# A change to a kernel

A Trainium2 kernel in Tile. Each change is traced through the code before it is run; then its result is given, and at the end why.

## The kernel

This version passes the check below. Lines that stand in the diff are not repeated here, as marked.

~~~python
from contextlib import ExitStack
import concourse.bass as bass
import concourse.tile as tile
from concourse import mybir
# ... lines 5 to 10 stand in the diff
ALU = mybir.AluOpType
AX = mybir.AxisListType
LN_EPS = 1e-5
TOPK = 4
ROUTE_SCALE = 2.5
@with_exitstack
def kernel_body(
    ctx: ExitStack,
    tc: tile.TileContext,
    x: bass.AP,
    WsT: bass.AP,
    bs: bass.AP,
    WiT: bass.AP,
    bi: bass.AP,
    WoT: bass.AP,
    bo: bass.AP,
    WgT: bass.AP,
    bg: bass.AP,
    ln_w: bass.AP,
    ln_b: bass.AP,
    AT: bass.AP,
    gwT: bass.AP,
    gb: bass.AP,
    w13T: bass.AP,
    w2T: bass.AP,
    w13sT: bass.AP,
    w2sT: bass.AP,
    out: bass.AP,
):
    nc = tc.nc
    B, S, D = x.shape
    N = AT.shape[0]
    E = gwT.shape[1]
    I = w2T.shape[1]
    P = 128
    NC = D // P
    NG = 4
    J = B * S // (NG * P)
# ... lines 49 to 60 stand in the diff
    const = ctx.enter_context(tc.tile_pool(name="const", bufs=1))
    keep = ctx.enter_context(tc.tile_pool(name="keep", bufs=4))
    work = ctx.enter_context(tc.tile_pool(name="work", bufs=2))
    small = ctx.enter_context(tc.tile_pool(name="small", bufs=1))
    ps_gu = ctx.enter_context(tc.tile_pool(name="ps_gu", bufs=2, space=bass.MemoryType.PSUM))
    ps_y = ctx.enter_context(tc.tile_pool(name="ps_y", bufs=2, space=bass.MemoryType.PSUM))
    ps_t = ctx.enter_context(tc.tile_pool(name="ps_t", bufs=3, space=bass.MemoryType.PSUM))
    ps_r = ctx.enter_context(tc.tile_pool(name="ps_r", bufs=1, space=bass.MemoryType.PSUM))
    dram = ctx.enter_context(tc.tile_pool(name="dram", bufs=1, space=bass.MemoryType.DRAM))
    def quarter(t, g):
        half = S // 2
# ... lines 72 to 78 stand in the diff
    nc.scalar.activation(warm, warm, AF.Silu)
    xn = {0: load_x(0, keep, "xn")}
    lnw = const.tile([P, NC, 1], F32, name="lnw")
    nc.scalar.dma_start(out=lnw, in_=ln_w.rearrange("(c p) o -> p c o", p=P))
    lnb = const.tile([P, NC, 1], F32, name="lnb")
    nc.scalar.dma_start(out=lnb, in_=ln_b.rearrange("(c p) o -> p c o", p=P))
    raw = const.tile([P, NC, CAT], F32, name="raw")
    nc.scalar.dma_start(out=raw[:, :, 0:D], in_=WgT.rearrange("(c p) e -> p c e", p=P))
    nc.scalar.dma_start(out=raw[:, :, D : D + E], in_=gwT.rearrange("(c p) e -> p c e", p=P))
    nc.scalar.dma_start(out=raw[:, :, D + E : CAT], in_=WsT.rearrange("(c p) n -> p c n", p=P))
    wiw = const.tile([P, NC, N], F32, name="wiw")
    nc.scalar.dma_start(out=wiw, in_=WiT.rearrange("(c p) n -> p c n", p=P))
    brow = const.tile([1, D + 2 * N], F32, name="brow")
    nc.scalar.dma_start(out=brow[:, 0:D], in_=bg)
    nc.scalar.dma_start(out=brow[:, D : D + N], in_=bs)
    nc.scalar.dma_start(out=brow[:, D + N : D + 2 * N], in_=bi)
    gbb = const.tile([P, E], F32, name="gbb")
    nc.scalar.dma_start(out=gbb, in_=gb.broadcast_to([P, E]))
    xn[1] = load_x(1, keep, "xn")
    w13s = const.tile([P, NC, 2 * I], F32, name="w13s")
    nc.scalar.dma_start(out=w13s, in_=w13sT.rearrange("(c p) f -> p c f", p=P))
    w2s = const.tile([P, D], F32, name="w2s")
    nc.scalar.dma_start(out=w2s, in_=w2sT)
    w13 = const.tile([P, E, NC, 2 * I], F32, name="w13")
    w2 = const.tile([P, E, D], F32, name="w2")
    a_bd = const.tile([P, P], F32, name="a_bd")
    nc.gpsimd.memset(a_bd, 0.0)
    wob = const.tile([P, D], F32, name="wob")
    for g in range(NG):
        nc.scalar.dma_start(out=a_bd[32 * g : 32 * g + N, 32 * g : 32 * g + N], in_=AT)
        nc.scalar.dma_start(out=wob[32 * g : 32 * g + N, :], in_=WoT)
        nc.scalar.dma_start(out=wob[32 * g + ONE : 32 * g + ONE + 1, :], in_=bo)
    for e in range(0, E, 4):
        for c in range(NC):
            nc.sync.dma_start(
                out=w13[:, e : e + 4, c, :],
                in_=w13T[e : e + 4, c * P : (c + 1) * P, :].rearrange("e p f -> p e f"),
            )
        nc.sync.dma_start(
            out=w2[:, e : e + 4, :], in_=w2T[e : e + 4].rearrange("e p f -> p e f")
        )
    ident = const.tile([P, P], F32, name="ident")
    make_identity(nc, ident)
    ones = const.tile([P, P], F32, name="ones")
    nc.gpsimd.memset(ones, 1.0)
    neg_half = const.tile([P, J], F32, name="neg_half")
    nc.gpsimd.memset(neg_half, -0.5)
    iota_i = const.tile([P, E], I32, name="iota_i")
    nc.gpsimd.iota(iota_i, pattern=[[1, E]], base=0, channel_multiplier=0)
    iota = const.tile([P, 1, E], F32, name="iota")
    nc.vector.tensor_copy(iota[:, 0, :], iota_i)
# ... lines 130 to 140 stand in the diff
    iota_p = const.tile([P, 1], F32, name="iota_p")
# ... lines 142 to 150 stand in the diff
    nc.vector.tensor_add(raw[:, :, D + E : CAT], raw[:, :, D + E : CAT], wiw)
    nc.vector.tensor_add(brow[:, D : D + N], brow[:, D : D + N], brow[:, D + N : D + 2 * N])
    wcat = const.tile([P, NC, CAT], F32, name="wcat")
    for c in range(NC):
        nc.vector.tensor_scalar_mul(wcat[:, c, 0:D], raw[:, c, 0:D], lnw[:, c, :])
        nc.vector.tensor_copy(wcat[:, c, D : D + E], raw[:, c, D : D + E])
        nc.vector.tensor_scalar_mul(wcat[:, c, D + E : CAT], raw[:, c, D + E : CAT], lnw[:, c, :])
    lnb_r = const.tile([P, NC, P], F32, name="lnb_r")
    for c in range(NC):
        nc.vector.tensor_scalar_mul(lnb_r[:, c, :], ones, lnb[:, c, :])
    bcat = const.tile([P, D + N], F32, name="bcat")
    pb = ps_t.tile([P, 512], F32, tag="xt", name="pb")
    for lo, w, at in ((0, D, 0), (D + E, N, D)):
        for c in range(NC):
            nc.tensor.matmul(
                pb[:, at : at + w], lhsT=lnb_r[:, c, :], rhs=raw[:, c, lo : lo + w],
                start=(c == 0), stop=False,
            )
        nc.tensor.matmul(
            pb[:, at : at + w], lhsT=ones[0:1, :], rhs=brow[:, at : at + w], start=False, stop=True
        )
    nc.vector.tensor_copy(bcat, pb[:, 0 : D + N])
    gate, hhs, sc = {}, {}, {}
    def prepare(g):
        st = small.tile([P, J, 6], F32, tag="st", name=f"st_{g}")
        mv = small.tile([P, J, 2], F32, tag="mv", name=f"mv_{g}")
        v2 = small.tile([P, J], F32, tag="v2", name=f"v2_{g}")
        rs = small.tile([P, J], F32, tag="rs", name=f"rs_{g}")
        rs2 = small.tile([P, J], F32, tag="rs2", name=f"rs2_{g}")
        for j in range(J):
            nc.vector.bn_stats(st[:, j, :], xn[g][:, j, :])
            nc.vector.bn_aggr(mv[:, j, :], st[:, j, :])
        nc.vector.tensor_scalar_add(v2, mv[:, :, 1], LN_EPS)
        nc.gpsimd.tensor_tensor(rs, v2, neg_half, ALU.pow)
        nc.vector.tensor_mul(v2, rs, rs)
        nc.vector.tensor_mul(v2, v2, mv[:, :, 1])
        nc.vector.tensor_scalar_add(v2, v2, LN_EPS)
        nc.gpsimd.tensor_tensor(rs2, v2, neg_half, ALU.pow)
        gate[g] = keep.tile([P, J, D], F32, tag="gate", name=f"gate_{g}")
        sm = small.tile([P, J, E + N], F32, tag="sm", name=f"sm_{g}")
        for j in range(J):
            nc.vector.tensor_scalar(
                xn[g][:, j, :], xn[g][:, j, :], mv[:, j, 0:1], rs[:, j : j + 1],
                ALU.subtract, ALU.mult,
# ... lines 195 to 201 stand in the diff
            for c in range(NC):
                for j in (jj, jj + 1):
                    nc.tensor.transpose(
                        pt[:, c * T + (j - jj) * P : c * T + (j - jj + 1) * P],
                        xn[g][:, j, c * P : (c + 1) * P],
                        ident,
                    )
            xnT = work.tile([P, NC, T], F32, tag="xnT", name=f"xnT_{g}_{jj}", bufs=3)
            nc.scalar.copy(xnT, pt.rearrange("p (c t) -> p c t", c=NC))
            for j in (jj, jj + 1):
                pc = ps_y.tile([P, 512], F32, tag="y", name=f"pc_{g}_{j}")
                for c in range(NC):
                    nc.tensor.matmul(
                        pc[:, 0:CAT], lhsT=xnT[:, c, (j - jj) * P : (j - jj + 1) * P],
                        rhs=wcat[:, c, :], start=(c == 0), stop=(c == NC - 1),
                    )
                nc.vector.scalar_tensor_tensor(
                    gate[g][:, j, :], pc[:, 0:D], rs2[:, j : j + 1], bcat[:, 0:D],
                    ALU.mult, ALU.add,
                )
                nc.scalar.copy(sm[:, j, :], pc[:, D:CAT])
            gu = ps_gu.tile([P, 2, T], F32, tag="gu", name=f"gus_{g}_{jj}")
            for i in range(2):
                for c in range(NC):
                    nc.tensor.matmul(
                        gu[:, i, :], lhsT=w13s[:, c, i * I : (i + 1) * I], rhs=xnT[:, c, :],
                        start=(c == 0), stop=(c == NC - 1),
                    )
            hh = hhs[g][:, jj * P : (jj + 2) * P]
            nc.scalar.activation(hh, gu[:, 0, :], AF.Silu)
            nc.vector.tensor_mul(hh, gu[:, 1, :], hh)
# ... lines 233 to 241 stand in the diff
        nc.vector.tensor_mul(us, sm[:, :, E : E + N], rs2.unsqueeze(2).broadcast_to([P, J, N]))
        nc.vector.tensor_add(
            u_tok[:, :, g, 0:N], us,
# ... lines 245 to 277 stand in the diff
        nc.tensor.matmul(pr[:, 0:E], lhsT=before, rhs=rows, start=True, stop=True)
        nc.tensor.matmul(pr[:, E : 2 * E], lhsT=ones, rhs=rows, start=True, stop=True)
        ci = small.tile([P, E], I32, tag="ci", name=f"ci_{h}")
        nc.vector.tensor_scalar_add(ci, pr[:, E : 2 * E], float(P - 1))
        nc.vector.tensor_single_scalar(ci, ci, P.bit_length() - 1, op=ALU.logical_shift_right)
        nt = small.tile([P, E], F32, tag="nt", name=f"nt_{h}")
        nc.vector.tensor_copy(nt, ci)
        end = small.tile([P, 1, E], F32, tag="end", name=f"end_{h}")
        nc.vector.tensor_tensor_scan(end[:, 0, :], ones[:, 0:E], nt, 0.0, ALU.mult, ALU.add)
        off = small.tile([P, E, 1], F32, tag="off", name=f"off_{h}")
        nc.vector.tensor_sub(off[:, :, 0], end[:, 0, :], nt)
        nc.vector.scalar_tensor_tensor(
# ... lines 290 to 354 stand in the diff
        )
# ... lines 356 to 372 stand in the diff
    end1 = const.tile([P, CH], F32, name="end1")
    miss = const.tile([P, 1], F32, name="miss")
    n_miss = const.tile([1, 1], I32, name="n_miss")
    per = P // CH
    def at(t, s):
        return t[:, s % J, s // J :: per]
    def gather_u():
        for jj in range(0, J, 4):
            pu = ps_t.tile([P, 512], F32, tag="xt", name=f"pu_{jj}")
            for j in range(jj, jj + 4):
                nc.tensor.transpose(
                    pu[:, (j - jj) * P : (j - jj + 1) * P],
                    U[:, j, :],
                    ident,
                )
            nc.vector.tensor_copy(U[:, jj : jj + 4, :], pu.rearrange("p (j t) -> p j t", j=4))
    def run(first):
        for s in range(L):
            if first and s == 0:
                nc.scalar.activation(at(H, 0), at(U, 0), AF.Tanh)
                continue
            pr = ps_r.tile([P, CH], F32, tag="rec", name="pr")
            nc.tensor.matmul(
                pr, lhsT=a_bd, rhs=(h_in if s == 0 else at(H, s - 1)), start=True, stop=True
            )
            hs = small.tile([P, CH], F32, tag="hs", name="hs", bufs=2)
            nc.vector.tensor_add(hs, pr, at(U, s))
            nc.scalar.activation(at(H, s), hs, AF.Tanh)
            if s % 4 == 3:
                yield
    def hand_on():
        end = at(H, L - 1)
        nc.vector.tensor_copy(h_in[:, 1:CH], end[:, 0 : CH - 1])
        for g in (1, 3):
            nc.vector.tensor_copy(
                h_in[32 * g : 32 * (g + 1), 0:1], end[32 * (g - 1) : 32 * g, CH - 1 : CH]
            )
    def recurrence():
        gather_u()
        nc.gpsimd.memset(h_in, 0.0)
        yield
        yield from run(True)
        hand_on()
        nc.vector.tensor_copy(end1, at(H, L - 1))
        yield from run(False)
        ne = small.tile([P, CH], F32, tag="ne", name="ne")
        nc.vector.tensor_tensor(ne, end1, at(H, L - 1), ALU.not_equal)
        nc.vector.tensor_reduce(miss, ne, AX.X, ALU.add)
        pn = ps_r.tile([P, CH], F32, tag="rec", name="pn")
        nc.tensor.matmul(pn[0:1, 0:1], lhsT=miss, rhs=ones[:, 0:1], start=True, stop=True)
        nc.vector.tensor_copy(n_miss, pn[0:1, 0:1])
    def general():
        r = nc.values_load(
            n_miss[0:1, 0:1], min_val=0, max_val=P * CH,
            skip_runtime_bounds_check_because="a count of P * CH comparisons",
        )
# ... lines 429 to 443 stand in the diff
                )
                for i in range(n):
                    eid[t + i] = got[i]
            xr = work.tile([P, 2, D], F32, tag="xrow", name=f"xrow_{h}_{t}", bufs=3)
            for i in range(2):
                nc.gpsimd.indirect_dma_start(
                    out=xr[:, i, :], out_offset=None, in_=xs[h],
                    in_offset=bass.IndirectOffsetOnAxis(
                        ap=rows_in[h][:, t + i : t + i + 1], axis=0
                    ),
                )
            pt = ps_t.tile([P, NC, 2, P], F32, tag="xt", name=f"xt_{h}_{t}")
            for c in range(NC):
                for i in range(2):
                    nc.tensor.transpose(pt[:, c, i, :], xr[:, i, c * P : (c + 1) * P], ident)
            xT[t] = work.tile([P, NC, 2, P], F32, tag="xT", name=f"xT_{h}_{t}")
            nc.scalar.copy(xT[t], pt)
        def first(t):
            gu = ps_gu.tile([P, 2, 2 * I], F32, tag="gu", name=f"gu_{h}_{t}")
            for i in range(2):
                for c in range(NC):
                    nc.tensor.matmul(
                        gu[:, i, :], lhsT=xT[t][:, c, i, :],
                        rhs=w13[:, bass.ds(eid[t + i], 1), c, :],
                        start=(c == 0), stop=(c == NC - 1),
                    )
            hh = work.tile([P, 2, I], F32, tag="hh", name=f"hh_{h}_{t}")
            nc.scalar.activation(hh, gu[:, :, 0:I], AF.Silu)
            nc.vector.tensor_mul(hh, gu[:, :, I : 2 * I], hh)
            hid[t] = hh
        def turn(t):
            ph = ps_t.tile([P, 2, P], F32, tag="xt", name=f"ph_{h}_{t}")
            for i in range(2):
                nc.tensor.transpose(ph[:, i, :], hid[t][:, i, :], ident)
            hid[t] = work.tile([P, 2, P], F32, tag="hT", name=f"hT_{h}_{t}")
            nc.vector.tensor_copy(hid[t], ph)
        def second(t):
            y = ps_y.tile([P, 2, D], F32, tag="y", name=f"y_{h}_{t}")
            for i in range(2):
                nc.tensor.matmul(
                    y[:, i, :], lhsT=hid[t][:, i, :], rhs=w2[:, bass.ds(eid[t + i], 1), :],
                    start=True, stop=True,
                )
            yr = work.tile([P, 2, D], F32, tag="yrow", name=f"yrow_{h}_{t}")
            nc.vector.tensor_copy(yr, y)
            for i in range(2):
                ins = nc.gpsimd.indirect_dma_start(
                    out=ys[h],
                    out_offset=bass.IndirectOffsetOnAxis(
                        ap=rows_out[h][:, t + i : t + i + 1], axis=0
                    ),
                    in_=yr[:, i, :], in_offset=None,
                )
# ... lines 497 to 521 stand in the diff
                nc.tensor.matmul(
                    po[:, b, :], lhsT=H[32 * g : 32 * g + ONE + 1, j + b, :],
                    rhs=wob[32 * g : 32 * g + ONE + 1, :], start=True, stop=True,
                )
            o = gate[g][:, j : j + 2, :]
            nc.vector.scalar_tensor_tensor(o, o, 1.0, po, ALU.add, ALU.mult)
            nc.vector.scalar_tensor_tensor(
                o, o, 0.5, xm, ALU.mult, ALU.add
            )
            py = ps_y.tile([P, 2, D], F32, tag="y", name=f"ysh_{g}_{j}")
            for b in range(2):
                nc.tensor.matmul(
                    py[:, b, :], lhsT=hhs[g][:, (j + b) * P : (j + b + 1) * P], rhs=w2s,
                    start=True, stop=True,
                )
# ... lines 537 to 549 stand in the diff
                        ins.ins, sins.name,
                        mybir.DependencyInfo(
                            mybir.DependencyClass.Sync, mybir.DependencyReason.DATA
                        ),
                        reason="all results of the half are scattered",
                    )
                for k in range(TOPK):
                    nc.vector.scalar_tensor_tensor(
                        yt[:, b, :], y4[:, k, :], wk[h][:, jt, k : k + 1], yt[:, b, :],
                        ALU.mult, ALU.add,
                    )
            nc.scalar.activation(yt, yt, AF.Silu)
            nc.vector.tensor_mul(yt, o, yt)
            nc.vector.tensor_add(xr, yt, xr)
# ... lines 564 to 596 stand in the diff
    import concourse.bacc as _bacc
    import concourse.tile as _tile
    from concourse import mybir as _mybir
    from concourse.bass_utils import run_bass_kernel_spmd as _run
    def arr(name):
        return _np.asarray(inputs[name])
    laid = {
        "x": arr("L0_attn_x"),
        "WsT": arr("L0_attn_Ws").T,
        "bs": arr("L0_attn_bs")[None, :],
        "WiT": arr("L0_attn_Wi").T,
        "bi": arr("L0_attn_bi")[None, :],
        "WoT": arr("L0_attn_Wo").T,
        "bo": arr("L0_attn_bo")[None, :],
        "WgT": arr("L0_attn_Wg").T,
        "bg": arr("L0_attn_bg")[None, :],
        "ln_w": arr("L0_attn_ln_w")[:, None],
        "ln_b": arr("L0_attn_ln_b")[:, None],
        "AT": arr("L0_attn_A").T,
        "gwT": arr("L0_ffn_gate_w").T,
        "gb": arr("L0_ffn_gate_b")[None, :],
        "w13T": arr("L0_ffn_w13").transpose(0, 2, 1),
        "w2T": arr("L0_ffn_w2").transpose(0, 2, 1),
        "w13sT": arr("L0_ffn_w13_s").T,
        "w2sT": arr("L0_ffn_w2_s").T,
    }
    nc = _bacc.Bacc("TRN2", target_bir_lowering=False, num_devices=1)
    arrays, args = {}, []
    for name, v in laid.items():
        a = _np.ascontiguousarray(v)
        arrays[f"in_{name}_dram"] = a
        args.append(nc.dram_tensor(f"in_{name}_dram", a.shape, _mybir.dt.from_np(a.dtype), kind="ExternalInput").ap())
    for i, (shape, dtype) in enumerate(_OUTS):
        dt = _mybir.dt.from_np(_np.dtype(dtype))
        args.append(nc.dram_tensor(f"out_{i}_dram", shape, dt, kind="ExternalOutput").ap())
    with _tile.TileContext(nc) as tc:
        kernel_body(tc, *args)
    r = _run(nc, [arrays], core_ids=[0])
    got = tuple(r.results[0][f"out_{i}_dram"] for i in range(len(_OUTS)))
    return got[0]
~~~

## The check

Each version is built for the chip and then run in the instruction-level simulator with its race detector on. The run must end, and the outputs must be finite and agree with the reference within bounds. A version can fail by a data race, a semaphore race, a deadlock, NaN or inf, wrong values, a read of memory that it has not written, or a refusal by the build. The simulator fills memory that was never written with NaN and refuses most reads of bytes that still belong to an earlier tile. Tile gives a tile its slot at its first write; tiles of one tag take their slots in the order in which the code first writes them, while other ready work may be reordered; a deadlock over slots is found when the kernel is built. The race detector takes semaphore waits and drains, with what follows from them, as order. Queue order serves between TensorE's matmuls and transposes, except in the row-tile case below; on another engine it does not order a compute instruction's write after an earlier compute instruction's read, whatever the distance. It also counts as data races, when nothing orders them, two engines on one PSUM bank and 32-partition quadrant, reads included; two matmuls from different row tiles of one tiling mode into one bank and quadrant; and two Pool instructions in which different Q7 cores both read or both write the same 16 partitions, the cores being counted from each operand's start partition. A wait on an engine's compute instruction covers its earlier compute instructions. Most reads of SBUF or PSUM bytes last written under another tensor's name are refused, padding included.

## Change 1, to the kernel above

~~~diff
--- before.py
+++ after.py
@@ -5,6 +5,7 @@
 from concourse.masks import make_identity, make_upper_triangular
 from concourse._compat import with_exitstack
 F32 = mybir.dt.float32
+BF16 = mybir.dt.bfloat16
 I32 = mybir.dt.int32
 U32 = mybir.dt.uint32
 AF = mybir.ActivationFunctionType
@@ -49,12 +50,14 @@
     L = 32
     CH = P * J // L
     T = 2 * P
-    NH = 2
-    QH = NG // NH
-    JT = QH * J
-    NT = JT * TOPK + E - 1
-    NT += NT % 2
-    RH = QH * P * J
+    PARTS = ((0,), (1, 2), (3,))
+    PART = {g: p for p, gs in enumerate(PARTS) for g in gs}
+    JT = [len(gs) * J for gs in PARTS]
+    RP = [len(gs) * J * P for gs in PARTS]
+    NT = [jt * TOPK + E for jt in JT]
+    MT = [40, 74, 40]
+    JM, NM, RM = max(JT), max(NT), max(RP)
+    BITS = 6
     CAT = D + E + N
     ONE = N
     assert B == 2 and NC == 2 and I == P and J == 8 and N == 16
@@ -72,7 +75,8 @@
         return t[g // 2, (g % 2) * half : (g % 2 + 1) * half, :].rearrange("(p j) d -> p j d", j=J)
     def load_x(g, pool, name):
         t = pool.tile([P, J, D], F32, tag=name, name=f"{name}_{g}", bufs=2)
-        nc.sync.dma_start(out=t, in_=quarter(x, g))
+        for j in range(0, J, 2):
+            nc.sync.dma_start(out=t[:, j : j + 2, :], in_=quarter(x, g)[:, j : j + 2, :])
         return t
     warm = const.tile([P, 1], F32, name="warm")
     nc.vector.memset(warm, 0.0)
@@ -130,11 +134,18 @@
     iota_s = const.tile([P, P], F32, name="iota_s")
     nc.gpsimd.iota(iota_s, pattern=[[1, P]], base=0, channel_multiplier=0,
                    allow_small_or_imprecise_dtypes=True)
-    val = const.tile([P, JT, TOPK], F32, name="val")
-    nc.gpsimd.iota(val, pattern=[[TOPK * P * J, QH], [TOPK, J], [1, TOPK]], base=1,
-                   channel_multiplier=TOPK * J, allow_small_or_imprecise_dtypes=True)
-    spare = const.tile([P, NT], F32, name="spare")
-    nc.gpsimd.iota(spare, pattern=[[P, NT]], base=TOPK * RH + 1, channel_multiplier=1,
+    vali = const.tile([P, 2, JM * TOPK], I32, name="vali")
+    for i in range(2):
+        nc.gpsimd.iota(vali[:, i, :], pattern=[[TOPK * P * J, JM // J], [TOPK, J], [1, TOPK]],
+                       base=1, channel_multiplier=TOPK * J)
+    nc.vector.tensor_single_scalar(vali[:, 0, :], vali[:, 0, :], BITS, op=ALU.logical_shift_right)
+    nc.vector.tensor_single_scalar(
+        vali[:, 1, :], vali[:, 1, :], (1 << BITS) - 1, op=ALU.bitwise_and
+    )
+    val = const.tile([P, 2, JM * TOPK], BF16, name="val")
+    nc.vector.tensor_copy(val, vali)
+    spare = const.tile([P, NM], F32, name="spare")
+    nc.gpsimd.iota(spare, pattern=[[P, NM]], base=0, channel_multiplier=1,
                    allow_small_or_imprecise_dtypes=True)
     iota_pi = const.tile([P, 1], I32, name="iota_pi")
     nc.gpsimd.iota(iota_pi, pattern=[[1, 1]], base=0, channel_multiplier=1)
@@ -142,9 +153,11 @@
     nc.vector.tensor_copy(iota_p, iota_pi)
     before = const.tile([P, P], F32, name="before")
     make_upper_triangular(nc, before, diag=False)
-    going = const.tile([P, E, JT], F32, name="going")
-    nc.gpsimd.memset(going, 1.0)
-    nc.gpsimd.memset(going[:, :, 0:1], 0.0)
+    going = {}
+    for n in sorted(set(JT)):
+        going[n] = const.tile([P, E, n], F32, name=f"going_{n}")
+        nc.gpsimd.memset(going[n], 1.0)
+        nc.gpsimd.memset(going[n][:, :, 0:1], 0.0)
     u_tok = const.tile([P, J, NG, 32], F32, name="u_tok")
     nc.gpsimd.memset(u_tok, 0.0)
     nc.gpsimd.memset(u_tok[:, :, :, ONE : ONE + 1], 40.0)
@@ -195,7 +208,8 @@
             )
         hhs[g] = keep.tile([P, J * P], F32, tag="hhs", name=f"hhs_{g}")
         nc.sync.dma_start(
-            out=xs[g // QH].rearrange("(g p j) d -> p g j d", g=QH, j=J)[:, g % QH], in_=xn[g]
+            out=xs[PART[g]].rearrange("(g p j) d -> p g j d", p=P, j=J)[:, PARTS[PART[g]].index(g)],
+            in_=xn[g],
         )
         for jj in range(0, J, 2):
             pt = ps_t.tile([P, 512], F32, tag="xt", name=f"pt_{g}_{jj}")
@@ -233,9 +247,9 @@
             if jj == J - 2 and g + 2 < NG:
                 xn[g + 2] = load_x(g + 2, keep, "xn")
             yield
-        h, r = g // QH, (g % QH) * J
-        if g % QH == 0:
-            sc[h] = small.tile([P, JT, E], F32, tag="sc", name=f"sc_{h}")
+        h, r = PART[g], PARTS[PART[g]].index(g) * J
+        if r == 0:
+            sc[h] = small.tile([P, JT[h], E], F32, tag="sc", name=f"sc_{h}")
         nc.scalar.activation(sc[h][:, r : r + J, :], sm[:, :, 0:E], AF.Tanh, scale=0.5)
         nc.scalar.activation(gate[g], gate[g], AF.Tanh, scale=0.5)
         us = small.tile([P, J, N], F32, tag="us", name=f"us_{g}")
@@ -245,33 +259,33 @@
             bcat[:, D : D + N].unsqueeze(1).broadcast_to([P, J, N]),
         )
         yield
-    wk, texp, rows_in, rows_out = {}, {}, {}, {}
+    wk, texp, used, rows_in, rows_out = {}, {}, {}, {}, {}
     def route(h):
-        s = sc[h]
+        s, jt, ntile = sc[h], JT[h], NT[h]
         nc.vector.tensor_scalar(s, s, 0.5, 0.5, ALU.mult, ALU.add)
-        bia = small.tile([P, JT, E], F32, tag="bia", name=f"bia_{h}")
-        nc.vector.tensor_add(bia, s, gbb.unsqueeze(1).broadcast_to([P, JT, E]))
-        m8 = small.tile([P, JT, 8], F32, tag="m8", name=f"m8_{h}")
-        i8 = small.tile([P, JT, 8], U32, tag="i8", name=f"i8_{h}")
-        for j in range(JT):
+        bia = small.tile([P, jt, E], F32, tag="bia", name=f"bia_{h}")
+        nc.vector.tensor_add(bia, s, gbb.unsqueeze(1).broadcast_to([P, jt, E]))
+        m8 = small.tile([P, jt, 8], F32, tag="m8", name=f"m8_{h}")
+        i8 = small.tile([P, jt, 8], U32, tag="i8", name=f"i8_{h}")
+        for j in range(jt):
             nc.vector.max(m8[:, j, :], bia[:, j, :])
             nc.vector.max_index(i8[:, j, :], m8[:, j, :], bia[:, j, :])
-        f8 = small.tile([P, JT, 8, 1], F32, tag="f8", name=f"f8_{h}")
+        f8 = small.tile([P, jt, 8, 1], F32, tag="f8", name=f"f8_{h}")
         nc.vector.tensor_copy(f8[:, :, :, 0], i8)
-        oh = work.tile([P, JT, TOPK, E], F32, tag="y4", name=f"oh_{h}")
+        oh = work.tile([P, jt, TOPK, E], F32, tag="y4", name=f"oh_{h}")
         for k in range(TOPK):
             nc.vector.tensor_tensor(
-                oh[:, :, k, :], f8[:, :, k, :].broadcast_to([P, JT, E]),
-                iota.broadcast_to([P, JT, E]), ALU.is_equal,
+                oh[:, :, k, :], f8[:, :, k, :].broadcast_to([P, jt, E]),
+                iota.broadcast_to([P, jt, E]), ALU.is_equal,
             )
         yield
-        mask = small.tile([P, E, JT], F32, tag="mask", name=f"mask_{h}")
+        mask = small.tile([P, E, jt], F32, tag="mask", name=f"mask_{h}")
         nc.vector.tensor_reduce(mask, oh.rearrange("p j k e -> p e j k"), AX.X, ALU.add)
         rows = small.tile([P, E], F32, tag="rows", name=f"rows_{h}")
         nc.vector.tensor_reduce(rows, mask, AX.X, ALU.add)
-        pos = small.tile([P, E, JT], F32, tag="pos", name=f"pos_{h}")
+        pos = small.tile([P, E, jt], F32, tag="pos", name=f"pos_{h}")
         nc.vector.tensor_tensor_scan(
-            pos.rearrange("p e j -> p (e j)"), going.rearrange("p e j -> p (e j)"),
+            pos.rearrange("p e j -> p (e j)"), going[jt].rearrange("p e j -> p (e j)"),
             mask.rearrange("p e j -> p (e j)"), 0.0, ALU.mult, ALU.add,
         )
         pr = ps_t.tile([P, 512], F32, tag="xt", name=f"pr_{h}")
@@ -290,65 +304,69 @@
             off[:, :, 0], off[:, :, 0], float(P), pr[:, 0:E], ALU.mult, ALU.add
         )
         nc.vector.scalar_tensor_tensor(
-            pos, pos, -1.0, off.broadcast_to([P, E, JT]), ALU.add, ALU.add
-        )
-        tmp = work.tile([P, JT, TOPK, E], F32, tag="y4", name=f"tmp_{h}")
+            pos, pos, -1.0, off.broadcast_to([P, E, jt]), ALU.add, ALU.add
+        )
+        tmp = work.tile([P, jt, TOPK, E], F32, tag="y4", name=f"tmp_{h}")
         nc.vector.tensor_mul(
-            tmp, oh, pos.rearrange("p e j -> p j e").unsqueeze(2).broadcast_to([P, JT, TOPK, E])
-        )
-        sf = small.tile([P, JT, TOPK], F32, tag="sf", name=f"sf_{h}")
+            tmp, oh, pos.rearrange("p e j -> p j e").unsqueeze(2).broadcast_to([P, jt, TOPK, E])
+        )
+        sf = small.tile([P, jt, TOPK], F32, tag="sf", name=f"sf_{h}")
         nc.vector.tensor_reduce(sf, tmp, AX.X, ALU.add)
-        slot = small.tile([P, JT * TOPK], I32, tag="slot", name=f"slot_{h}")
+        slot = small.tile([P, jt * TOPK], I32, tag="slot", name=f"slot_{h}")
         nc.vector.tensor_copy(slot, sf.rearrange("p j k -> p (j k)"))
-        sa = small.tile([P, JT * TOPK, 1], I32, tag="sa", name=f"sa_{h}")
+        sa = small.tile([P, jt * TOPK, 1], I32, tag="sa", name=f"sa_{h}")
         nc.vector.tensor_single_scalar(
             sa[:, :, 0], slot, P.bit_length() - 1, op=ALU.logical_shift_right
         )
-        fa = small.tile([P, JT * TOPK, 1], F32, tag="fa", name=f"fa_{h}")
+        fa = small.tile([P, jt * TOPK, 1], F32, tag="fa", name=f"fa_{h}")
         nc.vector.tensor_copy(fa, sa)
-        fb = small.tile([P, JT * TOPK, 1], F32, tag="fb", name=f"fb_{h}")
+        fb = small.tile([P, jt * TOPK, 1], F32, tag="fb", name=f"fb_{h}")
         nc.vector.scalar_tensor_tensor(
             fb[:, :, 0], fa[:, :, 0], -float(P), sf.rearrange("p j k -> p (j k)"),
             ALU.mult, ALU.add,
         )
         ptab = ps_r.tile([P, 512], F32, tag="rec", name=f"ptab_{h}")
-        C = 4
-        for c0 in range(0, JT * TOPK, C):
-            hot_b = work.tile([P, C, P], F32, tag="hot_b", name=f"hot_b_{h}_{c0}")
+        C = 8
+        for c0 in range(0, jt * TOPK, C):
+            hot_b = work.tile([P, C, P], BF16, tag="hot_b", name=f"hot_b_{h}_{c0}")
             nc.vector.tensor_tensor(
                 hot_b, fb[:, c0 : c0 + C, :].broadcast_to([P, C, P]),
                 iota_s.unsqueeze(1).broadcast_to([P, C, P]), ALU.is_equal,
             )
-            hot_a = work.tile([P, C, NT], F32, tag="hot_a", name=f"hot_a_{h}_{c0}")
+            hot_a = work.tile([P, C, ntile], BF16, tag="hot_a", name=f"hot_a_{h}_{c0}")
             nc.vector.tensor_tensor(
-                hot_a, fa[:, c0 : c0 + C, :].broadcast_to([P, C, NT]),
-                iota_s[:, 0:NT].unsqueeze(1).broadcast_to([P, C, NT]), ALU.is_equal,
-            )
-            nc.vector.tensor_mul(
-                hot_a, hot_a,
-                val.rearrange("p j k -> p (j k)")[:, c0 : c0 + C].unsqueeze(2)
-                .broadcast_to([P, C, NT]),
-            )
+                hot_a, fa[:, c0 : c0 + C, :].broadcast_to([P, C, ntile]),
+                iota_s[:, 0:ntile].unsqueeze(1).broadcast_to([P, C, ntile]), ALU.is_equal,
+            )
+            hot_v = work.tile([P, C, 2, ntile], BF16, tag="hot_v", name=f"hot_v_{h}_{c0}")
+            for i in range(2):
+                nc.vector.tensor_mul(
+                    hot_v[:, :, i, :], hot_a,
+                    val[:, i, c0 : c0 + C].unsqueeze(2).broadcast_to([P, C, ntile]),
+                )
             for c in range(C):
                 nc.tensor.matmul(
-                    ptab[:, 0:NT], lhsT=hot_b[:, c, :], rhs=hot_a[:, c, :],
-                    start=(c0 + c == 0), stop=(c0 + c == JT * TOPK - 1),
-                )
-            if c0 % 16 == 12:
+                    ptab[:, 0 : 2 * ntile], lhsT=hot_b[:, c, :],
+                    rhs=hot_v[:, c, :, :].rearrange("p i t -> p (i t)"),
+                    start=(c0 + c == 0), stop=(c0 + c == jt * TOPK - 1),
+                )
+            if c0 % 16 == 8:
                 yield
-        tab = small.tile([P, NT], F32, tag="tab", name=f"tab_{h}")
-        nc.vector.tensor_scalar(tab, ptab[:, 0:NT], -1.0, 0.0, ALU.add, ALU.max)
-        rows_in[h] = keep.tile([P, NT], I32, tag="rows_in", name=f"rows_in_{h}")
-        nc.vector.tensor_copy(rows_in[h], tab)
+        tab = small.tile([P, ntile], F32, tag="tab", name=f"tab_{h}")
+        nc.vector.tensor_copy(tab, ptab[:, ntile : 2 * ntile])
+        nc.vector.scalar_tensor_tensor(
+            tab, ptab[:, 0:ntile], float(1 << BITS), tab, ALU.mult, ALU.add
+        )
+        rows_in[h] = keep.tile([P, ntile], I32, tag="rows_in", name=f"rows_in_{h}", bufs=2)
+        nc.vector.tensor_scalar(rows_in[h], tab, -1.0, 0.0, ALU.add, ALU.max)
         nc.vector.tensor_single_scalar(
             rows_in[h], rows_in[h], TOPK.bit_length() - 1, op=ALU.logical_shift_right
         )
-        free = small.tile([P, NT], F32, tag="free", name=f"free_{h}")
-        nc.vector.scalar_tensor_tensor(free, ptab[:, 0:NT], 0.0, spare, ALU.is_equal, ALU.mult)
-        rows_out[h] = keep.tile([P, NT], I32, tag="rows_out", name=f"rows_out_{h}")
-        nc.vector.scalar_tensor_tensor(
-            rows_out[h], ptab[:, 0:NT], -1.0, free, ALU.add, ALU.add
-        )
+        free = small.tile([P, ntile], F32, tag="free", name=f"free_{h}")
+        nc.vector.tensor_scalar_add(free, spare[:, 0:ntile], float(TOPK * RP[h] + 1))
+        nc.vector.scalar_tensor_tensor(free, tab, 0.0, free, ALU.is_equal, ALU.mult)
+        rows_out[h] = keep.tile([P, ntile], I32, tag="rows_out", name=f"rows_out_{h}", bufs=2)
+        nc.vector.scalar_tensor_tensor(rows_out[h], tab, -1.0, free, ALU.add, ALU.add)
         te = small.tile([P, E], F32, tag="te", name=f"te_{h}")
         nc.vector.tensor_tensor(
             te, iota_p.broadcast_to([P, E]), end[:, 0, :], ALU.is_ge
@@ -356,17 +374,20 @@
         tf = small.tile([P, 1], F32, tag="tf", name=f"tf_{h}")
         nc.vector.tensor_reduce(tf, te, AX.X, ALU.add)
         pe = ps_t.tile([P, 512], F32, tag="xt", name=f"pe_{h}")
-        nc.tensor.matmul(pe[0:1, 0:NT], lhsT=tf, rhs=ident[:, 0:NT], start=True, stop=True)
-        texp[h] = keep.tile([1, NT], I32, tag="texp", name=f"texp_{h}")
-        nc.vector.tensor_scalar_min(texp[h], pe[0:1, 0:NT], float(E - 1))
-        wk[h] = keep.tile([P, JT, TOPK], F32, tag="wk", name=f"wk_{h}")
-        nc.vector.tensor_mul(tmp, oh, s.unsqueeze(2).broadcast_to([P, JT, TOPK, E]))
+        nc.tensor.matmul(pe[0:1, 0:ntile], lhsT=tf, rhs=ident[:, 0:ntile], start=True, stop=True)
+        used[h] = keep.tile([1, 1], I32, tag="used", name=f"used_{h}")
+        nc.vector.tensor_copy(used[h], end[0:1, 0, E - 1 : E])
+        texp[h] = keep.tile([1, ntile], I32, tag="texp", name=f"texp_{h}")
+        nc.vector.tensor_scalar_min(texp[h], pe[0:1, 0:ntile], float(E - 1))
+        wk[h] = keep.tile([P, jt, TOPK], F32, tag="wk", name=f"wk_{h}")
+        nc.vector.tensor_mul(tmp, oh, s.unsqueeze(2).broadcast_to([P, jt, TOPK, E]))
         nc.vector.tensor_reduce(wk[h], tmp, AX.X, ALU.add)
-        den = small.tile([P, JT], F32, tag="den", name=f"den_{h}")
+        den = small.tile([P, jt], F32, tag="den", name=f"den_{h}")
         nc.vector.tensor_reduce(den, wk[h], AX.X, ALU.add)
         nc.vector.reciprocal(den, den)
         nc.vector.tensor_scalar_mul(den, den, ROUTE_SCALE)
-        nc.vector.tensor_mul(wk[h], wk[h], den.unsqueeze(2).broadcast_to([P, JT, TOPK]))
+        nc.vector.tensor_mul(wk[h], wk[h], den.unsqueeze(2).broadcast_to([P, jt, TOPK]))
+        yield
     U = u_tok.rearrange("p j g n -> p j (g n)")
     H = const.tile([P, J, P], F32, name="H")
     h_in = const.tile([P, CH], F32, name="h_in")
@@ -429,15 +450,15 @@
         with tc.If(r > 0):
             with tc.For_i(0, 2 * CH, 1):
                 hand_on()
-                for _ in run(False):
-                    pass
-    def experts(h):
+                all_of(run(False))
+        yield
+    def experts(h, t0, t1):
         PE = [mybir.EngineType.PE]
         AHEAD = 8
         eid, xT, hid = {}, {}, {}
         def load(t):
-            if t % AHEAD == 0:
-                n = min(AHEAD, NT - t)
+            if (t - t0) % AHEAD == 0:
+                n = min(AHEAD, t1 - t)
                 _, got = nc.values_load_multi_w_load_instructions(
                     texp[h][0:1, t : t + n], engines=PE, min_val=0, max_val=E - 1,
                     skip_runtime_bounds_check_because="a sum of comparisons, at most E - 1",
@@ -497,25 +518,33 @@
                 tc.declare_no_dep(ins.ins, group=f"scatter{h}", reason="rows differ")
                 tc.add_to_no_dep_group(f"scatter{h}", ins.ins)
                 scattered[h].append(ins.ins)
-        for t in range(0, NT + 6, 2):
-            if t < NT:
+        for t in range(t0, t1 + 6, 2):
+            if t < t1:
                 load(t)
-            if 0 <= t - 2 < NT:
+            if t0 <= t - 2 < t1:
                 first(t - 2)
-            if 0 <= t - 4 < NT:
+            if t0 <= t - 4 < t1:
                 turn(t - 4)
-            if 0 <= t - 6 < NT:
+            if t0 <= t - 6 < t1:
                 second(t - 6)
             yield
+    def rest(h):
+        r = nc.values_load(
+            used[h][0:1, 0:1], min_val=0, max_val=NT[h],
+            skip_runtime_bounds_check_because="a sum of tile counts, at most NT",
+        )
+        with tc.If(r > MT[h]):
+            all_of(experts(h, MT[h], NT[h]))
+        yield
     def finish(g):
-        h = g // QH
+        h, gi = PART[g], PARTS[PART[g]].index(g)
         for j in range(0, J, 2):
             xr = work.tile([P, 2, D], F32, tag="xr", name=f"xr_{g}_{j}")
             nc.sync.dma_start(out=xr, in_=quarter(x, g)[:, j : j + 2, :])
             xm = work.tile([P, 2, D], F32, tag="xm", name=f"xm_{g}_{j}")
             nc.sync.dma_start(
                 out=xm,
-                in_=xs[h].rearrange("(g p j) d -> p g j d", g=QH, j=J)[:, g % QH, j : j + 2],
+                in_=xs[h].rearrange("(g p j) d -> p g j d", p=P, j=J)[:, gi, j : j + 2],
             )
             po = ps_y.tile([P, 2, D], F32, tag="y", name=f"po_{g}_{j}")
             for b in range(2):
@@ -537,13 +566,13 @@
             yt = work.tile([P, 2, D], F32, tag="yt", name=f"yt_{g}_{j}")
             nc.scalar.copy(yt, py)
             for b in range(2):
-                jt = (g % QH) * J + j + b
+                jt = gi * J + j + b
                 y4 = work.tile([P, TOPK, D], F32, tag="y4", name=f"y4_{g}_{j}_{b}")
                 ins = nc.sync.dma_start(
                     out=y4,
-                    in_=ys[h][0 : TOPK * RH, :].rearrange(
-                        "(g p j k) d -> p g j k d", g=QH, j=J, k=TOPK
-                    )[:, g % QH, j + b],
+                    in_=ys[h][0 : TOPK * RP[h], :].rearrange(
+                        "(g p j k) d -> p g j k d", p=P, j=J, k=TOPK
+                    )[:, gi, j + b],
                 )
                 for sins in scattered[h]:
                     tc.add_manual_dep(
@@ -564,33 +593,29 @@
             nc.sync.dma_start(out=quarter(out, g)[:, j : j + 2, :], in_=xr)
             yield
     xs, ys, scattered = {}, {}, {}
-    for h in range(NH):
-        xs[h] = dram.tile([RH, D], F32, tag=f"xs{h}", name=f"xs_{h}")
-        ys[h] = dram.tile([TOPK * RH + NT * P, D], F32, tag=f"ys{h}", name=f"ys_{h}")
+    for h in range(len(PARTS)):
+        xs[h] = dram.tile([RP[h], D], F32, tag=f"xs{h}", name=f"xs_{h}")
+        ys[h] = dram.tile([TOPK * RP[h] + NT[h] * P, D], F32, tag=f"ys{h}", name=f"ys_{h}")
         scattered[h] = []
-    def begin(h):
-        for g in range(h * QH, (h + 1) * QH):
-            yield from prepare(g)
-        yield from route(h)
-    def end(h):
-        for g in range(h * QH, (h + 1) * QH):
-            yield from finish(g)
     def chain(*parts):
         for part in parts:
             yield from part
     def all_of(part):
         for _ in part:
             pass
-    def beside(main, rest, each):
-        for _ in main:
-            for _ in range(each):
-                next(rest, None)
-        all_of(rest)
-    all_of(begin(0))
-    beside(experts(0), chain(begin(1), recurrence()), 1)
-    general()
-    beside(experts(1), end(0), 1)
-    all_of(end(1))
+    def beside(main, back, each):
+        for n, _ in enumerate(main):
+            for _ in range(int((n + 1) * each) - int(n * each)):
+                next(back, None)
+        all_of(back)
+    all_of(chain(prepare(0), route(0)))
+    beside(experts(0, 0, MT[0]), chain(prepare(1), prepare(2), route(1)), 1)
+    beside(
+        experts(1, 0, MT[1]),
+        chain(rest(0), prepare(3), recurrence(), route(2), general(), finish(0)), 1,
+    )
+    beside(experts(2, 0, MT[2]), chain(rest(1), finish(1), finish(2)), 0.5)
+    all_of(chain(rest(2), finish(3)))
 _OUTS = [((2, 2048, 256), "float32")]
 def kernel(**inputs):
     import numpy as _np
~~~

### Trace

1. Inventory, in diff order.
 - BF16 is named. `PARTS`, `PART`, and lists `JT`, `RP`, `NT`, `MT`, with `BITS = 6`, replace the two halves.
 - `load_x` splits one DMA into four.
 - `vali`/`val` (I32, then BF16) replace F32 `val`; `spare` gets base 0; `going` becomes a dict.
 - `prepare` changes its `xs` index and the `sc` shapes (tag `sc`, bufs 1).
 - `route` uses per-part sizes, BF16 `hot_b`/`hot_a`/`hot_v`, a `ptab` of `2 * ntile` columns, `rows_in`/`rows_out` with `bufs=2`, and new `used[h]`.
 - `general` gets a yield. `experts(h, t0, t1)` runs a range. `rest(h)` runs the tail under `tc.If`.
 - `finish` changes its indices. `beside` takes a fractional `each`. The driver order is new.

2. Sizes. J = 8 and TOPK = 4, so `JT = [8, 16, 8]`, `RP = [1024, 2048, 1024]` and `NT = [32+E, 64+E, 32+E]`. E is not printed. The expert loop steps by 2, and `MT = [40, 74, 40]` needs 74 <= 64+E, so E = 10 or more if the constants are consistent. With E = 16, NT = [48, 80, 48]. Used tiles are at most 32+E-1 for a one-group part, so the table is large enough.

3. `load_x`: each piece writes `t[:, j : j + 2, :]` for j = 0, 2, 4, 6, which covers all 8 rows. Closed.

4. Is `val` exact in BF16? The largest value is 4096 + 32*127 + 28 + 3 + 1 = 8192. Its high part is 8192 >> 6 = 128 and its low part is at most 63; both fit eight significant bits. The one-hot factors are 0 or 1. Matmul accumulates in fp32 per the Trainium skill's TensorE page, and each (slot, tile) has one contributor. `tab = hi * 64 + lo` restores the value, and 0 marks a free slot. Part 0 uses columns 0:32 and part 1 uses 0:64, which are the row numbers local to the part. Closed by `float(1 << BITS), tab, ALU.mult, ALU.add`.

5. Does `ptab` stay in its bank? 2 * 80 * 4 = 640 bytes, within 2 KiB. There is one start at `c0 + c == 0`, and stop falls on index 31 or 63. C = 8 divides 32 and 64. The `scalar_tensor_tensor` reads `ptab` from PSUM once and `tab` from SBUF, so it has one PSUM input. Closed.

6. `free`: `spare + TOPK*RP + 1`, kept where `tab == 0`, then minus 1. This gives `TOPK*RP + 128*t + p`, inside `ys` of `TOPK * RP[h] + NT[h] * P` rows. Closed.

7. `rows_in`, bufs=2, three parts: does `rows_in_2` overwrite a tile still to be read? It takes the slot of `rows_in_0`, whose last readers are in `rest(0)`. The chain is `rest(0), prepare(3), recurrence(), route(2)`, so those readers are written first. Closed.

8. Tags shared across the interleaving. `rec` (bufs 1) is used by `ptab` and `pr`; `route(2)` follows `recurrence()` in one chain, so they do not overlap. `y4` (bufs 2) holds `oh` and `tmp` across yields; `finish(0)` comes only after `route(2)` in the chain, and `experts` uses no `y4`. `sc` (bufs 1): `sc[1]` first comes at the end of `prepare(1)`, after `route(0)` is complete. Closed.

9. `used[h]` is written from `end[0:1, 0, E - 1 : E]`, the inclusive scan's last element, before `rest(h)` is called. Its writer precedes its reader. Closed.

10. `beside(experts(1, 0, MT[1]), chain(rest(0), ...), 1)`: where does `rest(0)` land? In `beside`, `main` is advanced first. Trip n = 0 of `experts(1, ...)`, t = 0: `load(0)` runs; `first(-2)` and the rest are skipped; then it yields. `int(1) - int(0)` is 1, so `next(back, None)` runs the whole of `rest(0)` up to its yield, `If` included. At this point `xT_1_0` has been written by `nc.scalar.copy(xT[t], pt)` but its reader `first(0)` has not been written; that comes at t = 2.

11. Question: are there slots for the tail's `xT` tiles? `xT[t] = work.tile([P, NC, 2, P], F32, tag="xT", ...)` carries no `bufs`, and `work` has `bufs=2`. `xT_1_0` holds one slot. Inside the `If`, `all_of(experts(0, 40, 48))` starts with t = 40: `load(40)` takes the second slot with `xT_0_40`. At t = 42, `load(42)` comes before `first(40)`, so `xT_0_42` needs a third slot unless an earlier tile is released. Normally a load two ahead uses slot two and the next load reuses the slot that `first` has freed. Here the slot order is `xT_1_0`, `xT_0_40`, `xT_0_42`.

12. Could `first(40)` free a slot instead? `first(40)` is written after `load(42)` in the body, but it is ready work once `xT_0_40` exists, so it may be reordered ahead and release that slot. Then `xT_0_42` can take it. So that one tile alone does not prove a cycle if slots are taken from a free pool rather than in rotation. The whole tail could go through one slot: `first(40)`, `load(42)`, `first(42)`, and so on, with gu, hh and hT each having two slots. The suspicion needs the other held tiles.

13. Held tiles at that moment are only `xT_1_0`: its `xrow` and `pt` were consumed by `load(0)`, and `gu`, `hh`, `hT`, `y` of part 1 do not exist yet. Whether the scheduler takes the slot in rotation is not shown by the printed lines. With one free `xT` slot, a free-pool allocator with reordering survives; an allocator that rotates meets the cycle, because the release of `xT_1_0` needs `first(0)`, whose `gu_1_0` is first written after `gu_0_40` within the `If`, and the `If` is one unit.

14. The second tail: `beside(experts(2, ...), chain(rest(1), ...), 0.5)`. For n = 0, `int(0.5) - 0` is 0; for n = 1, `int(1.0) - int(0.5)` is 1. By then `load(0)`, `load(2)` and `first(0)` of part 2 are written. Live: `xT_2_2`, unread until `first(2)`; `hh_2_0`, unread until `turn(0)`. Tags `xT` and `hh` thus each have one slot left. In `rest(1)`, t = 74, 76, 78: `xT` and `hh` each go one at a time if reordered. `turn(74)` follows `first(76)` in code order, and `hh_1_76` needs the slot of `hh_1_74`, which `turn(74)` frees.

15. Correction to step 12: does reordering reach these releases? Within `first(76)`, `gu_1_76` may be computed, then the Silu into `hh_1_76` waits for `turn(74)`; that needs `ph` (`ps_t`, 3 slots), first written after `xt_1_78`'s `pt` only if `load(78)` comes earlier in code. At t = 78 the order is `load(78)`, `first(76)`, `turn(74)`. `pt` for 78 must be first written before `ph_1_74`; it needs only `ps_t` and `xrow`, so it proceeds. Copying it into `xT_1_78` needs the slot of `xT_1_76`, freed by `first(76)`'s matmuls, which need a `gu` slot: `gu_1_74` is already consumed. So a lazy order exists, provided ready work is drawn past a blocked write on in-order engines: the scalar `copy` into `xT_1_78` precedes the Silu of `first(76)` only in code, not in the schedule. A cycle is not forced by tag order alone.

16. `finish`: `[:, gi, j + b]` indexes part-local groups; `jt = gi * J + j + b` matches `wk[h]`. Scatters made in `rest(h)` are appended to `scattered[h]` within the `If`, and `finish(g)` adds a Sync dependency on `ins.ins` of those: `finish(0)` after `rest(0)`, `finish(1)` after `rest(1)`. This is a dependency from an instruction inside a conditional block to one outside; how it is resolved there is not shown.

17. Weighing. Arithmetic, shapes, banks and order of parts close. The exposed place is the `tc.If` tail written between `load(0)` and `first(0)` of the next part, with live `xT` and later `hh` tiles in two-slot tags. Inside a unit that cannot interleave with later code, the tail runs a pipeline written for two free slots with only one. If the slots must come in rotation, `xT_0_42` waits on `first(0)`, which lies beyond the `If`. That makes a build-time slot deadlock the leading forecast, with a dependency fault from the conditional scatters second. The reordering in steps 12 and 15 is the line by which it could still pass.

Verdict before the run: it deadlocks (chance of passing: 40 in 100).

### Result

The version deadlocked.

~~~text
DeadlockException: Deadlock detected!
Tile xr_0_4_4183 (needed by I-4184, InstDMACopy from kernel.py::543) is waiting for a slot of tag 'xr' of pool 'work' (bufs=2); all of that tag's slots are held by xr_0_0_4047, xr_0_2_4115.
Tile xm_0_4_4185 (needed by I-4186, InstDMACopy from kernel.py::545) is waiting for a slot of tag 'xm' of pool 'work' (bufs=2); all of that tag's slots are held by xm_0_0_4049, xm_0_2_4117.
Tile xT_0_40_1938 (needed by I-1908, BassTileConditionalBlock from kernel.py::536) is waiting for a slot of tag 'xT' of pool 'work' (bufs=2); only 1 of that tag's slots is held (by xT_1_0_1899), but this control-flow block can't start until as many are free as its body uses.
If the tiles on a line above must be live at the same time, raise bufs= for their tag or give some of them another tag.
  line 657, in kernel: with _tile.TileContext(nc) as tc:
~~~

## Trying a fix

Step 11 found it: `xT_1_0` holds one of two `xT` slots across the `If` containing `xT_0_40`, whose release lies beyond it. Step 14 finds `rest(1)` likewise exposed. Each tail can be put at a point where no main expert tile is live; extra slots might simply be used by the body.

~~~diff
--- before.py
+++ after.py
@@ -611,9 +611,11 @@
     all_of(chain(prepare(0), route(0)))
     beside(experts(0, 0, MT[0]), chain(prepare(1), prepare(2), route(1)), 1)
+    all_of(rest(0))
     beside(
         experts(1, 0, MT[1]),
-        chain(rest(0), prepare(3), recurrence(), route(2), general(), finish(0)), 1,
+        chain(prepare(3), recurrence(), route(2), general(), finish(0)), 1,
     )
-    beside(experts(2, 0, MT[2]), chain(rest(1), finish(1), finish(2)), 0.5)
+    all_of(rest(1))
+    beside(experts(2, 0, MT[2]), chain(finish(1), finish(2)), 0.5)
     all_of(chain(rest(2), finish(3)))
 _OUTS = [((2, 2048, 256), "float32")]
~~~

Each `beside` exhausts its expert pipeline, so every `xT` and `hh` tile written before a tail has its readers written before it too, and both slots can become free. The `xr` and `xm` waits should go with the blocked tail. The `rec` and `hs` tiles are likewise consumed before `general()`. No space is added. The remaining risk is a fault hidden so far, such as the dependencies from conditional scatters to `finish`, or `general()` beside live expert registers. Chance of passing: 77 in 100.

The patched version passed the check.

The pass bears out that the tails build once no main expert tile is live across them; the patched version was not run on a chip. The patch cures the fault for the check. It gives up the place of `rest(0)` and `rest(1)` inside the expert loops of the next part, while `prepare`, `route` and `finish` stay interleaved there. The move of `rest(1)` was not run alone, so its need is not proven.

## Why change 1 failed

The deciding rule comes from the message: a control-flow block whose body first writes its tiles of a tag, as here with `xT`, starts only when as many slots of that tag are free as its body uses. Reordering inside the body cannot lower that count. The `xr` line of the message follows from it: `finish(0)` reads `ys` behind the scatters of `rest(0)`, so its first two `xr` tiles keep their slots while the block cannot start. Before the change `experts` stood under no `If`, and each `beside` ran one half's pipeline to its end before the next half's began, so its loads took slots one by one.

On a chip. The build stops while the instructions are being ordered, so no program exists and nothing reaches a chip.

The trace in hindsight. The forecast was right. Steps 11 and 13 decided it: step 11 counts the slots, and step 13 holds in that the release needs `first(0)`, whose `gu_1_0` is first written after `gu_0_40`.

Step 11 is false in "`load(40)` takes the second slot with `xT_0_40`": the message shows `xT_0_40` itself waiting, with only `xT_1_0` holding a slot. Step 12 is false in "The whole tail could go through one slot": the block starts only with two `xT` slots free, and one was. Step 13 is false in "With one free `xT` slot, a free-pool allocator with reordering survives": the block waits for a count of slots, so rotation does not matter.

Both rested on a guess about how a conditional block takes slots; the message settles it. So step 17 is false where it calls that reordering "the line by which it could still pass". Steps 14 and 15 assumed E = 16, which is not printed, and the message does not name the `rest(1)` block. With that E, step 14 is false in "`xT` and `hh` each go one at a time if reordered" and step 15 in "So a lazy order exists": by the same rule that block needs two free `xT` slots, `xT_2_2` holds one, and its reader `first(2)` is written after the block.

The second suspicion, Sync dependencies on scatters inside the `If`, also stands in the patched version, which passes.

To carry over. When a Tile `If` is written while tiles of a tag that its body also uses are live, as between the stages of a pipeline, count for each shared tag the slots the block's body uses against those held by tiles whose readers are written after the block.
